# A change to a kernel

A Trainium2 kernel in raw Bass. Each change is traced through the code before it is run; then its result is given, and at the end why.

## The inputs

From the reference program:

~~~python
kernel_name = 'mk_decoder_postln_d4_seqx_r8_b44de6'
~~~

The reference program's inputs, by name, type and shape:

~~~text
x: float32 [4, 512, 128]
ctx_1024: float32 [4, 77, 128]
mask_1x1xSxS2_ik0: int32 [1, 1, 512, 77]
L0_attn_Wq: float32 [128, 128]
L0_attn_bq: float32 [128]
L0_attn_Wk: float32 [128, 128]
L0_attn_bk: float32 [128]
L0_attn_Wv: float32 [128, 128]
L0_attn_bv: float32 [128]
L0_attn_Wo: float32 [128, 128]
L0_attn_bo: float32 [128]
L0_xattn_Wk1: float32 [16, 128, 8]
L0_xattn_Wv1: float32 [16, 128, 8]
L0_xattn_Wq1: float32 [16, 128, 8]
L0_xattn_Wo1: float32 [128, 128]
L0_xattn_bo1: float32 [128]
L0_xattn_Wk2: float32 [16, 128, 8]
L0_xattn_Wv2: float32 [16, 128, 8]
L0_xattn_Wq2: float32 [16, 128, 8]
L0_xattn_Wo2: float32 [128, 128]
L0_xattn_bo2: float32 [128]
L0_xattn_Wf: float32 [128, 128]
L0_xattn_bf: float32 [128]
L0_xattn_g1: float32 [128]
L0_xattn_b1: float32 [128]
L0_xattn_g2: float32 [128]
L0_xattn_b2: float32 [128]
L0_xattn_g3: float32 [128]
L0_xattn_b3: float32 [128]
L0_ffn_w_int8: int32 [128, 128]
L0_ffn_weight_scale: float32 []
L0_ffn_bias: float32 [128]
L1_attn_Wq: float32 [128, 128]
L1_attn_bq: float32 [128]
L1_attn_Wk: float32 [128, 128]
L1_attn_bk: float32 [128]
L1_attn_Wv: float32 [128, 128]
L1_attn_bv: float32 [128]
L1_attn_Wo: float32 [128, 128]
L1_attn_bo: float32 [128]
L1_xattn_Wq: float32 [128, 128]
L1_xattn_bq: float32 [128]
L1_xattn_Wk: float32 [128, 128]
L1_xattn_bk: float32 [128]
L1_xattn_Wv: float32 [128, 128]
L1_xattn_bv: float32 [128]
L1_xattn_Wo: float32 [128, 128]
L1_xattn_bo: float32 [128]
L1_ffn_Wr: float32 [128, 8]
L1_ffn_br: float32 [8]
L1_ffn_W1: float32 [8, 128, 512]
L1_ffn_b1: float32 [8, 512]
L1_ffn_W2: float32 [8, 512, 128]
L1_ffn_b2: float32 [8, 128]
L2_attn_encoder_hidden_states: float32 [1, 256, 128]
L2_attn_scorer_logits: float32 [1, 256]
L2_attn_ln1_g: float32 [128]
L2_attn_ln1_b: float32 [128]
L2_attn_c_attn_w: float32 [128, 384]
L2_attn_c_attn_b: float32 [384]
L2_attn_attn_proj_w: float32 [128, 128]
L2_attn_attn_proj_b: float32 [128]
L2_attn_lnx_g: float32 [128]
L2_attn_lnx_b: float32 [128]
L2_attn_q_attn_w: float32 [128, 128]
L2_attn_q_attn_b: float32 [128]
L2_attn_x_kv_w: float32 [128, 256]
L2_attn_x_kv_b: float32 [256]
L2_attn_x_proj_w: float32 [128, 128]
L2_attn_x_proj_b: float32 [128]
L2_attn_ln2_g: float32 [128]
L2_attn_ln2_b: float32 [128]
L2_attn_fc_w: float32 [128, 512]
L2_attn_fc_b: float32 [512]
L2_attn_mlp_proj_w: float32 [512, 128]
L2_attn_mlp_proj_b: float32 [128]
L2_xattn_Wq: float32 [128, 128]
L2_xattn_bq: float32 [128]
L2_xattn_Wk: float32 [128, 128]
L2_xattn_bk: float32 [128]
L2_xattn_Wv: float32 [128, 128]
L2_xattn_bv: float32 [128]
L2_xattn_Wo: float32 [128, 128]
L2_xattn_bo: float32 [128]
L2_ffn_Wr: float32 [128, 16]
L2_ffn_br: float32 [16]
L2_ffn_W1: float32 [16, 128, 512]
L2_ffn_b1: float32 [16, 512]
L2_ffn_W2: float32 [16, 512, 128]
L2_ffn_b2: float32 [16, 128]
L3_attn_in_proj_weight: float32 [3072, 128]
L3_attn_in_proj_bias: float32 [3072]
L3_attn_out_proj_weight: float32 [128, 1024]
L3_attn_out_proj_bias: float32 [128]
L3_xattn_Wq: float32 [128, 128]
L3_xattn_bq: float32 [128]
L3_xattn_Wk: float32 [128, 128]
L3_xattn_bk: float32 [128]
L3_xattn_Wv: float32 [128, 128]
L3_xattn_bv: float32 [128]
L3_xattn_Wo: float32 [128, 128]
L3_xattn_bo: float32 [128]
L3_ffn_ws1: float32 [128, 128]
L3_ffn_bs1: float32 [128]
L3_ffn_ws2: float32 [128, 128]
L3_ffn_bs2: float32 [128]
L3_ffn_We1: float32 [31, 128, 128]
L3_ffn_Be1: float32 [31, 128]
L3_ffn_We2: float32 [31, 128, 128]
L3_ffn_Be2: float32 [31, 128]
L3_ffn_Wr: float32 [128, 31]
L3_ffn_br: float32 [31]
~~~

## The kernel

This version passes the check below. Parts that the changes do not touch are left out, as marked.

~~~python
from contextlib import ExitStack
import numpy as np
import concourse.bass as bass
from concourse import mybir
F32 = mybir.dt.float32
BF16 = mybir.dt.bfloat16
I32 = mybir.dt.int32
ALU = mybir.AluOpType
ACT = mybir.ActivationFunctionType
AX_X = mybir.AxisListType.X
P = 128
B, S, D = 4, 512, 128
QT = S // P
Q_SLOTS, K_SLOTS, C_SLOTS = 3, 2, 3
# ... lines 15 to 21 left out
HG = 4
MASKED = -(2.0 ** 100)
F1, FT1 = 512, 4
E1, E2, E3 = 8, 16, 32
K1, K2, K3 = 1, 2, 3
LH, LD = 16, 64
LP = LH * LD
BAND = [(kt, qt) for qt in range(QT) for kt in range(max(qt - 1, 0), min(qt + 2, QT))]
PACKED = (
    [("ident", P), ("rot", P), ("cos", S), ("sin", S), ("band", len(BAND) * P)]
    + [(f"{n}_{w}", D) for n in ("L0a", "L0s", "L0c", "L1a", "L1c", "L2s", "L2c", "L2x", "L3c")
       for w in ("wq", "wk", "wv", "wo")]
    + [(f"{n}_{w}", 1) for n in ("L0a", "L1a", "L1c", "L2s", "L2c", "L2x", "L3c") for w in ("bq", "bk")]
# ... lines 35 to 43 stand in the diff
    + [(f"{n}_bo", D) for n in ("L0a", "L0s", "L0c", "L1a", "L1c", "L2s", "L2c", "L2x", "L3c")]
    + [("bf", D), ("q8_b", D), ("mlp_b", D), ("br1", E1), ("br2", E2), ("br3", E3 - 1), ("scorer", SE)]
)
def offsets(names):
    at, out = 0, {}
# ... lines 49 to 53 left out
PACK_AT, PACK_W = offsets(PACKED)
ROW_AT, ROW_W = offsets(ROWS)
def since(eng, sem, n):
    if n > 0:
        eng.wait_ge(sem, n)
class Own:
    def __init__(self, eng, sem):
        self.eng, self.sem, self.n = eng, sem, 0
    def mark(self, ins):
        ins.then_inc(self.sem, 1)
        self.n += 1
    def wait(self):
        since(self.eng, self.sem, self.n)
class Stage:
    def __init__(self, nc, *names):
        self.nc, self.names = nc, names
    def __enter__(self):
        self.ctx = ExitStack()
        self.sems = [self.ctx.enter_context(self.nc.semaphore(n)) for n in self.names]
        self.block_ctx = ExitStack()
        self.block = self.block_ctx.enter_context(self.nc.Block())
        return self.block, *self.sems
    def __exit__(self, *e):
        self.block_ctx.__exit__(*e)
        if e[0] is None:
            numbers = sorted(s.num for s in self.sems)
            starts = [n for n in numbers if n - 1 not in numbers]
            ends = [n for n in numbers if n + 1 not in numbers]
            for first, last in zip(starts, ends):
                self.nc.gpsimd.sem_clear(range(first, last + 1))
            self.nc.all_engine_barrier()
        self.ctx.__exit__(*e)
        return False
# ... lines 87 to 89 left out
        self.masks, self.rope, self.bias, self.local, self.own_keys = masks, rope, bias, local, own_keys
        self.kn = min(nk, P)
        self.kt = (nk + P - 1) // P
        self.wide = self.kt > 1
# ... lines 94 to 116 left out
    def __init__(self, kind, u, att=None, post=None, dest=None, affine=None):
        self.kind, self.u, self.att, self.post, self.dest, self.affine = kind, u, att, post, dest, affine
# ... lines 119 to 126 left out
        self.at = []
# ... lines 128 to 157 left out
        if job.kind in ("load", "unload"):
# ... lines 159 to 185 left out
        first = 1 if job.kind == "quantized" else 0
# ... lines 187 to 225 left out
        begin = max(self.max_end, self.ready[u] + self.lead(job))
# ... lines 227 to 269 left out
        for i, (when, ends) in enumerate(self.exp_at):
# ... lines 271 to 289 left out
        before = self.before.get(job)
# ... lines 291 to 373 left out
        ring = K_SLOTS if job.att.wide else C_SLOTS
        same = [j for j in self.atts if j.att.wide == job.att.wide]
# ... lines 376 to 378 left out
        self.before, last = {}, {}
# ... lines 380 to 384 left out
        queue = sorted(self.at, key=lambda x: x[0:2])
        items = {item: self.needs(item) for _, _, item in queue}
        stream = {"max": None, "exp": None, "values": None}
        for _, _, item in queue:
# ... lines 389 to 393 left out
        self.order, self.use, self.roots = [], {}, {}
# ... lines 395 to 433 left out
def build(nc, io):
    ctx = ExitStack()
    with ctx:
        def sb(name, shape, dt=F32):
            return ctx.enter_context(nc.sbuf_tensor(name, shape, dt))
# ... lines 439 to 442 left out
        def col(name, a=0, b=None):
            at, width = PACK_AT[name]
            return pack[:, at + a:at + (width if b is None else b)]
        def row(name):
            at, width = ROW_AT[name]
            return rows[:, at:at + width]
        ident = col("ident")
        ones = sb("ones", [3, P], BF16)
        ident_bf = sb("ident_bf", [P, 2, P], BF16)
        masks_bf = sb("masks_bf", [P, 2, 6 * P], BF16)
        ctx_mask_q = sb("ctx_mask_q", [P, QT * SC], BF16)
# ... lines 454 to 459 stand in the diff
        hres = sb("hres", [P, B, QT, D])
# ... lines 461 to 464 left out
        work = sb("work", [P, 4, S])
# ... lines 466 to 470 left out
        o_raw = sb("o_raw", [P, S])
        probs = sb("probs", [P, 2, HG, S])
# ... lines 473 to 476 left out
        ot = sb("ot", [P, QT, D])
        oT = sb("oT", [P, S])
# ... lines 479 to 490 left out
        gates = sb("gates", [P, B, QT, 32])
        r1 = sb("r1", [P, QT])
        e_b2 = sb("e_b2", [32, 3, D])
        gatesT = work[0:32]
        experts = values[:].rearrange("p k t h e -> p (k t h e)").rearrange("p (r n) -> p r n", r=4)
        ring = experts.rearrange("p r n -> p (r n)")
# ... lines 497 to 502 left out
        hid = sb("hid", [P, FT1, S])
        psM = ps("psM", [P, 4, 512])
        psE = ps("psE", [P, 2, 512])
        psA = ps("psA", [P, 512])
        psB = ps("psB", [P, 512])
# ... lines 508 to 513 stand in the diff
            mask_k_i = work[0:SC, 1, :].bitcast(I32)
            w_q8_i = work[:, 2, 0:D].bitcast(I32)
            mask_f = hres[:].rearrange("p u t d -> p (u t d)")[:, 0:6 * P]
# ... lines 517 to 520 left out
            def _(sp):
                sp.dma_start(row_f, io["rows"]).then_inc(loads, 16)
                sp.dma_start(mask_f, io["masks"]).then_inc(loads, 16)
                sp.dma_start(mask_q_i, io["mask_q"]).then_inc(loads, 16)
# ... lines 525 to 532 left out
                for hb in range(2):
# ... lines 534 to 536 left out
                    for k in range(C_SLOTS):
                        sp.dma_start(kc_stack[64 * hb + R_BIAS:64 * hb + R_MAX, k],
                                     zeros_bf[:, 0:SC].unsqueeze(1).to_broadcast([3, H // 2, SC])).then_inc(zeroed, 16)
                sp.wait_ge(zeroed, 16 * 2 * (K_SLOTS + C_SLOTS))
                sp.wait_ge(halves_cast, 2)
                for both in (ident_bf, masks_bf):
                    for lo in (0, 64):
                        sp.dma_start(both[lo:lo + 64, 1, :], both[64 - lo:128 - lo, 0, :]).then_inc(rolled, 16)
                sp.wait_ge(row_parts, 1)
                sp.dma_start(rows[1:2, :], row_mid).then_inc(rolled, 16)
                sp.dma_start(rows[2:3, :], row_low).then_inc(rolled, 16)
                sp.wait_ge(rolled, 16 * 6)
                sp.wait_ge(loads, 16 * 12)
# ... lines 550 to 555 stand in the diff
                nc.gpsimd.memset(c_values[:], 0.0).then_inc(cast, 1)
                pool.wait_ge(cast, 5)
                nc.gpsimd.memset(c_values[0:SC], 1.0)
                nc.gpsimd.memset(gates[:], 1.0)
                nc.gpsimd.memset(ones[:], 1.0)
                nc.gpsimd.memset(half[:], -0.5)
            @block.scalar
            def _(act):
                act.wait_ge(loads, 16 * 12)
            @block.vector
            def _(dve):
                me = Own(dve, own)
                nc.vector.memset(values[:], 1.0)
# ... lines 569 to 574 stand in the diff
                nc.vector.tensor_scalar(ctx_mask_k[0:SC, :], mask_k_i, 0.0, MASKED, ALU.is_equal, ALU.mult)
# ... lines 576 to 598 left out
        def layer_norm(me, out, src, eps):
            n = src.shape[1]
            for t in range(n):
                last = nc.vector.bn_stats(stats[:, t, :], src[:, t, :])
                me.mark(last)
            me.wait()
            for t in range(n):
                me.mark(nc.vector.bn_aggr(mean_var[:, 0, t, :], stats[:, t, :]))
            me.wait()
            me.mark(nc.vector.tensor_scalar(var_eps[:, 0:n], mean_var[:, 0, 0:n, 1], eps, None, ALU.add))
            me.wait()
            inverse_root(me, rstd[:, 0:n], var_eps[:, 0:n])
            for t in range(n):
                me.mark(nc.vector.tensor_scalar(out[:, t, :], src[:, t, :], mean_var[:, 0, t, 0:1], rstd[:, t:t + 1],
                                                ALU.subtract, ALU.mult))
            me.wait()
        def turn(pe, out, src, n=QT):
            for t in range(n):
                last = nc.tensor.transpose(out[:, t * P:(t + 1) * P], src[:, t, :], ident)
            return last
# ... lines 619 to 641 left out
            return None
# ... lines 643 to 649 stand in the diff
                if c.wide:
# ... lines 651 to 655 left out
            for j in atts:
# ... lines 657 to 659 left out
                ring, like = (K_SLOTS if c.wide else C_SLOTS), [i for i in atts if i.att.wide == c.wide]
# ... lines 661 to 702 left out
            with Stage(nc, "max_scored", "max_taken", "exp_scored", "exp_taken", "pv_done", "x_full0", "x_full1",
# ... lines 704 to 956 left out
                def _(act):
                    for item in order:
# ... lines 959 to 988 left out
                        elif task == "rows_evac":
                            m = job
                            both = 2 * m.job.att.set_heads
                            src, free = wait_full(act, m, "rows")
                            if m.n >= 2:
                                act.wait_ge(rows_moved[m.n % 2], plan.sets[m.n - 2].moved)
                            nc.scalar.copy(max_rows[0:both, m.n % 2, :], src[0:both, :].bitcast(BF16)[:, 0:S])\
                                .then_inc(free, 1)
                        elif task == "o_copy":
                            e = job
                            b = use[e, "values"][0]
                            act.wait_ge(pv_done, e.key0 + e.job.att.kt)
# ... lines 1001 to 1006 stand in the diff
                        elif task == "turn_evac":
                            src, free = wait_full(act, job, "turn")
                            if turn_before[job]:
                                wait_full(act, turn_before[job], "out")
                            nc.scalar.copy(oT[:], src[:, :]).then_inc(free, 1)
                        elif task == "gelu":
                            f = item[2]
                            src, free = wait_full(act, job, "hidden", f)
# ... lines 1015 to 1339 left out
            def per_token(ap):
                return ap.unsqueeze(2).to_broadcast(wide)
# ... lines 1342 to 1348 left out
        def choose(me, top, lg, pr, pk, gt, per_token, iota):
# ... lines 1350 to 1355 left out
            for k in range(top):
# ... lines 1357 to 1372 left out
                if k < top - 1:
# ... lines 1374 to 1381 stand in the diff
            only_act = func != ACT.Relu
# ... lines 1383 to 1386 left out
            with Stage(nc, "w_loaded0", "w_loaded1", "w_loaded2", "w_loaded3", "r_full", "r_max", "r_exp", "g_ready", "b_full", "b_free", "a_full", "a_free",
# ... lines 1388 to 1390 left out
                w_loaded = [w_loaded0, w_loaded1, w_loaded2, w_loaded3]
# ... lines 1392 to 1398 left out
                def _(sp):
                    for n in range(J // per_slot):
                        since(sp, down, per_slot * (n - RING + 1))
                        sp.dma_start(experts[:, n % RING, :], io[weights][n % (n_exp // per_slot)])\
                            .then_inc(w_loaded[n % RING], 16)
                    if store is not None:
                        for u in range(B):
                            sp.wait_ge(x_done, u + 1)
                            sp.dma_start(store(u), xt[:, u:u + 1]).then_inc(stored, 16)
                        sp.wait_ge(stored, 16 * B)
# ... lines 1409 to 1412 left out
                def _(pe):
                    def up(j):
                        u = j // n_exp
                        n = j // per_slot
                        pe.wait_ge(w_loaded[n % RING], 16 * (n // RING + 1))
                        for f in range(ft):
                            n = ft * j + f
                            if only_act:
                                since(pe, act_h, n - 1)
                            elif n % 2 == 0:
                                since(pe, act_h, n // 2 - 1)
                            else:
                                since(pe, dve_h, n // 2 - 1)
                            nc.tensor.matmul(hidden_bank(n), w_of(j, True, f), xT[:, u, :], start=True, stop=True)\
                                .then_inc(h_full, 1)
                    def down_proj(j):
                        hidden_taken(pe, ft * (j + 1))
                        since(pe, taken, j - 1)
                        for t in range(QT):
                            for f in range(ft):
                                last = nc.tensor.matmul(psO[:, j % 2, t * P:(t + 1) * P],
                                                        probs[:, j % 2, f, t * P:(t + 1) * P], w_of(j, False, f),
                                                        start=f == 0, stop=f == ft - 1)
                        last.then_inc(down, 1)
# ... lines 1437 to 1458 left out
                    if store is None:
                        for u in range(B):
                            pe.wait_ge(x_done, u + 1)
                            since(pe, a_free, B + u)
                            turn(pe, psA, xt[:, u]).then_inc(a_full, 1)
                def hidden(eng, j, f):
                    u, n = j // n_exp, ft * j + f
                    e = j % n_exp
                    eng.wait_ge(h_full, n + 1)
                    if f < 2:
                        since(eng, down, j - 1)
                    return probs[:, j % 2, f, :], hidden_bank(n), col(b1, e * ft + f, e * ft + f + 1)
# ... lines 1471 to 1478 stand in the diff
                        for e in range(n_exp):
                            j = u * n_exp + e
                            for f in range(ft):
                                if only_act or (ft * j + f) % 2 == 0:
                                    out, src, bias = hidden(act, j, f)
                                    nc.scalar.activation(out, src, func, bias=bias).then_inc(act_h, 1)
                            if e == 0:
                                act.wait_ge(a_full, u + 1)
                                nc.scalar.copy(gatesT[0:n_exp, u, :], psA[0:n_exp, :]).then_inc(a_free, 1)
# ... lines 1488 to 1732 left out
                def _(pool):
                    me = Own(pool, own_pool3)
                    for item in order:
                        task, i = item[0:2]
                        if task == "add":
                            n = 4 * i + item[2]
                            pool.wait_ge(weighted, n + 1)
                            both = weighed[n % 2][:, :, 0:2, :]
                            me.mark(nc.gpsimd.tensor_tensor(both, both, weighed[n % 2][:, :, 2:4, :], ALU.add))
                            me.wait()
                            since(pool, projected, n - 2)
                            nc.gpsimd.tensor_tensor(summed[n % 3], weighed[n % 2][:, :, 0, :], weighed[n % 2][:, :, 1, :],
                                                    ALU.add).then_inc(added, 1)
                    pool.wait_ge(spread, 8 * QT)
                    nc.gpsimd.memset(q_stack[:], 1.0)
# ... lines 1748 to 1759 left out
        linear = {"linear": (col("wf"), row("bf")), "quantized": (w_q8[:], row("q8_b"))}
        segment(Plan([[
# ... lines 1762 to 1765 left out
            Job("linear", u, post="tail", dest=xt[:, u]),
# ... lines 1767 to 1774 stand in the diff
            Job("att", u, L2c, "inner2", yt[:, u], ("ln2_g", "ln2_b")),
# ... lines 1776 to 1782 stand in the diff
        ] for u in range(B)]), linear)
        moe_stage(3, E3, E3 - 1, K3, 1, ACT.Gelu, "experts3", 4, residuals=2,
                  store=lambda u: io["out"].rearrange("b (t p) d -> p b t d", p=P)[:, u:u + 1])
def kernel(**a):
# ... lines 1787 to 1796 left out
        hb, d, pr = m // 64, m // 8 % 8, m % 8
# ... lines 1798 to 1805 left out
    later = np.where(i[None, :] > i[:, None], MASKED, 0.0)
# ... lines 1807 to 1810 left out
    j = np.arange(S)
    dist = j[:, None] - j[None, :]
# ... lines 1813 to 1819 stand in the diff
    kv = a["L2_attn_x_kv_w"]
    cb, kb = a["L2_attn_c_attn_b"], a["L2_attn_x_kv_b"]
# ... lines 1822 to 1848 left out
    t["fc_b"] = a["L2_attn_fc_b"].reshape(FT1, P).T
# ... lines 1850 to 1857 stand in the diff
    t["l3_bv"] = a["L3_attn_in_proj_bias"][2 * LP:].reshape(LP // P, P).T
# ... lines 1859 to 1862 left out
    def experts(w1, w2):
# ... lines 1864 to 1869 stand in the diff
    mask = a["mask_1x1xSxS2_ik0"][0, 0]
    feature, local_j, head = np.arange(P)[:, None, None], np.arange(4)[None, :, None], np.arange(32)[None, None, :]
    sum_heads = (head == 2 * local_j + feature // LD).astype(f)
    arrays = {
# ... lines 1874 to 1878 left out
        "mask_q": mask.reshape(QT, P, SC).transpose(1, 0, 2).reshape(P, QT * SC),
# ... lines 1880 to 1887 stand in the diff
        "in_w": a["L3_attn_in_proj_weight"].T,
        "out_w": a["L3_attn_out_proj_weight"].T.reshape(LP // P, P, D).transpose(1, 0, 2),
        "sum_heads": sum_heads.reshape(P, 4 * 32),
        "spread_heads": np.tile(sum_heads.transpose(2, 1, 0), (4, 1, 1)).reshape(P, 4 * P),
# ... lines 1892 to 1894 left out
    io = {k: nc.dram_tensor(f"{k}_dram", v.shape, mybir.dt.from_np(v.dtype), kind="ExternalInput").ap()
          for k, v in arrays.items()}
    io["out"] = nc.dram_tensor("out_dram", (B, S, D), F32, kind="ExternalOutput").ap()
# ... lines 1898 to 1900 left out
~~~

## The check

Each version is built for the chip and then run in the instruction-level simulator with its race detector on. The run must end, and the outputs must be finite and agree with the reference within bounds. A version can fail by a data race, a semaphore race, a deadlock, NaN or inf, wrong values, a read of memory that it has not written, or a refusal by the build. The simulator fills memory that was never written with NaN and refuses most reads of bytes that still belong to an earlier tile. The race detector takes semaphore waits and drains, with what follows from them, as order. Queue order serves between TensorE's matmuls and transposes, except in the row-tile case below; on another engine it does not order a compute instruction's write after an earlier compute instruction's read, whatever the distance. It also counts as data races, when nothing orders them, two engines on one PSUM bank and 32-partition quadrant, reads included; two matmuls from different row tiles of one tiling mode into one bank and quadrant; and two Pool instructions in which different Q7 cores both read or both write the same 16 partitions, the cores being counted from each operand's start partition. A wait on an engine's compute instruction covers its earlier compute instructions. Most reads of SBUF or PSUM bytes last written under another tensor's name are refused, padding included.

## Change 1, to the kernel above

~~~diff
--- before.py
+++ after.py
@@ -35,9 +35,9 @@
     + [("wf", D), ("g1", 1), ("b1", 1), ("g2", D), ("b2", D), ("g3", D), ("b3", D), ("wscale", 1)]
     + [(f"{n}_{w}", 1) for n in ("ln1", "lnx", "ln2") for w in ("g", "b")]
     + [("fc", F1), ("fc_b", FT1), ("mlp", FT1 * D), ("enc", SE)]
-    + [("wr1", E1), ("wr2", E2), ("wr3", E3 - 1), ("e1_b1", E1 * FT1), ("e2_b1", E2 * FT1), ("e3_b1", E3)]
+    + [("wr1", E1), ("wr2", E2), ("wr3", E3 - 1), ("e3_b1", E3)]
     + [("l3_bq", LP // P), ("l3_bk", LP // P), ("l3_bv", LP // P), ("l3_bo", 1)]
-    + [("iota", 32)]
+    + [("iota", 48), ("ids", B * QT), ("lane", 1), ("dump1", 1), ("dump2", 1)]
 )
 ROWS = (
     [(f"{n}_bv", D) for n in ("L0a", "L1a", "L1c", "L2s", "L2c", "L2x", "L3c")]
@@ -454,6 +454,10 @@
         ctx_mask_k = sb("ctx_mask_k", [P, S], BF16)
         zeros_bf = sb("zeros_bf", [3, S], BF16)
         w_q8 = sb("w_q8", [P, D])
+        earlier_bf = sb("earlier_bf", [P, 2, P], BF16)
+        picked_bf = sb("picked_bf", [P, (B * QT + 1) * E2], BF16)
+        slot_i = sb("slot_i", [P, K2, B * QT], I32)
+        y_slot = sb("y_slot", [P, 3, 1], I32)
         xt = sb("xt", [P, B, QT, D])
         xT = sb("xT", [P, B, S])
         yt = sb("yt", [P, B, QT, D])
@@ -508,6 +512,20 @@
         psO = psM[:, 2:4, :]
         loads = ctx.enter_context(nc.semaphore("loads"))
         loads3 = ctx.enter_context(nc.semaphore("loads3"))
+        cleared = ctx.enter_context(nc.semaphore("cleared"))
+        sorted_rows = [nc.dram_tensor(f"sorted{li}", ((B * QT * top + n_exp - 1) * P, D + 2), F32, kind="Internal").ap()
+                       for li, n_exp, top in ((1, E1, K1), (2, E2, K2))]
+        CLEARS = 5
+        def clear_sorted_rows():
+            zeros = hid[:].rearrange("p a s -> p (a s)")
+            n = 0
+            for rows_of_stage in sorted_rows:
+                to = rows_of_stage.rearrange("(p r) w -> p (r w)", p=P)
+                for a in range(0, to.shape[1], FT1 * S):
+                    b = min(a + FT1 * S, to.shape[1])
+                    nc.scalar.dma_start(to[:, a:b], zeros[:, 0:b - a]).then_inc(cleared, 16)
+                    n += 1
+            assert n == CLEARS
         with Stage(nc, "cast", "zeroed", "halves_cast", "rolled", "row_parts", "own") as (
                 block, cast, zeroed, halves_cast, rolled, row_parts, own):
             mask_q_i = work[:, 0, 0:QT * SC].bitcast(I32)
@@ -550,6 +568,7 @@
             @block.gpsimd
             def _(pool):
                 nc.gpsimd.memset(zeros_bf[:], 0.0).then_inc(cast, 1)
+                nc.gpsimd.memset(hid[:], 0.0)
                 nc.gpsimd.memset(k_stack[:], 1.0).then_inc(cast, 1)
                 nc.gpsimd.memset(kc_stack[:], 1.0).then_inc(cast, 1)
                 nc.gpsimd.memset(q_stack[:], 1.0).then_inc(cast, 1)
@@ -569,6 +588,8 @@
                 me.mark(nc.vector.memset(ctx_mask_k[:], 0.0))
                 dve.wait_ge(loads, 16 * 12)
                 nc.vector.tensor_copy(ident_bf[:, 0, :], ident).then_inc(halves_cast, 1)
+                nc.vector.tensor_scalar(earlier_bf[:, 0, :], mask_f[:, 0:P], 0.0, None, ALU.is_lt)
+                nc.vector.memset(earlier_bf[:, 1, :], 1.0)
                 nc.vector.tensor_copy(masks_bf[:, 0, :], mask_f).then_inc(halves_cast, 1)
                 nc.vector.tensor_scalar(ctx_mask_q[:], mask_q_i, 0.0, MASKED, ALU.is_equal, ALU.mult)
                 me.wait()
@@ -643,7 +664,7 @@
         def flat(ap):
             return ap.rearrange("p t d -> p (t d)")
         bias_kept = [False] * K_SLOTS
-        def segment(plan, weights):
+        def segment(plan, weights, meanwhile=None):
             order, use = plan.order, plan.use
             def k_side(job):
                 c = job.att
@@ -1001,6 +1022,8 @@
                             if e.n:
                                 wait_full(act, plan.groups[e.n - 1], "gather")
                             nc.scalar.copy(o_raw[:], x_bank[b][:, :]).then_inc(x_free[b], 1)
+                            if meanwhile is not None and e.n == 0:
+                                meanwhile()
                         elif task == "turn_evac" and job.kind == "quantized":
                             src, free = wait_full(act, job, "turn")
                             nc.scalar.copy(xT[:, job.u, :], src[:, :]).then_inc(free, 1)
@@ -1374,8 +1397,374 @@
                     me.mark(nc.vector.scalar_tensor_tensor(out=pr, in0=pk, scalar=-4.0, in1=pr, op0=ALU.mult,
                                                            op1=ALU.add))
                 me.wait()
+        def routed_experts(li, n_exp, top, weights, ahead=None):
+            G = B * QT
+            NT = G * top + n_exp - 1
+            RW = D + 2
+            WIDE = 2 * FT1 * P + FT1
+            W_SLOTS, X_SLOTS, Y_SLOTS = 5, 3, 3
+            LAST_ROW = top * B * S
+            sorted_x = sorted_rows[li - 1]
+            by_token = nc.dram_tensor(f"by_token{li}", (LAST_ROW + P, D), F32, kind="Internal").ap()
+            def words(tile, a, *shape):
+                n = int(np.prod(shape))
+                names = " ".join("abc"[0:len(shape)])
+                sizes = {k: v for k, v in zip("abc", shape)}
+                return tile[:, a:a + n].rearrange(f"p ({names}) -> p {names}", **sizes)
+            probs_f = probs[:].rearrange("p a h s -> p (a h s)")
+            hid_f, work_f = (t[:].rearrange("p a s -> p (a s)") for t in (hid, work))
+            hres_f = hres[:].rearrange("p u t d -> p (u t d)")
+            ot_f = ot[:].rearrange("p t d -> p (t d)")
+            rows_of = [words(probs_f, 0, G, RW), words(ring, 0, G, RW)][0:top]
+            late = G * RW + 32
+            w_slot = [hid_f[:, 0:WIDE], work_f[:, 0:WIDE], ring[:, late:late + WIDE], ring[:, 0:WIDE],
+                      ring[:, WIDE:2 * WIDE]]
+            x_in = words(work_f, WIDE, X_SLOTS, RW)
+            hidden = words(probs_f, G * RW, 2, FT1, P)
+            x_turned = words(probs_f, G * RW + 2 * FT1 * P, 2, P)
+            y_out = words(probs_f, G * RW + 2 * FT1 * P + 2 * P, Y_SLOTS, D)
+            lg, pr = words(o_raw, 0, G, n_exp), words(o_raw, 256, G, n_exp)
+            picks = [words(ot_f, 256 * j, G, n_exp) for j in range(2)]
+            tmp, rank = words(oT, 0, G, n_exp), words(oT, 256, G, n_exp)
+            grid, chosen = words(hres_f, 0, NT, n_exp), words(hres_f, NT * n_exp, NT, n_exp)
+            at = [2 * NT * n_exp]
+            def small(n):
+                at[0] += n
+                return hres_f[:, at[0] - n:at[0]]
+            count, tiles, begin, base = (small(n_exp) for _ in range(4))
+            ends = [small(16 + n_exp) for _ in range(2)]
+            expert_f, valid, first_tile = (small(NT) for _ in range(3))
+            expert_i, keep_i, dump_i = (small(NT).bitcast(I32) for _ in range(3))
+            peak_r, sum_r, first_r = (small(G) for _ in range(3))
+            gatesT = xT[0:32]
+            gate_all = gates[:].rearrange("p u t e -> p (u t) e")[:, :, 0:n_exp]
+            wide = [P, G, n_exp]
+            table = [P, NT, n_exp]
+            def per_token(ap):
+                return ap.unsqueeze(2).to_broadcast(wide)
+            def id_of(rows_i):
+                return rows_i.bitcast(I32)[..., D + 1:D + 2]
+            with Stage(nc, "logits_full", "r_max", "r_exp", "copied", "picked", "ranked", "placeable", "placed", "listed",
+                       "g_full", "g_taken", "b_full", "b_taken", "w_loaded0", "w_loaded1", "w_loaded2", "w_loaded3",
+                       "w_loaded4", "x_loaded0", "x_loaded1", "x_loaded2", "t_full", "t_taken", "ua_full", "uv_full",
+                       "act_h", "dve_h", "down", "y_ready", "y_sent0", "y_sent1", "y_sent2", "y_back0", "y_back1",
+                       "y_back2", "y_back3", "x_done", "x_full", "x_free", "own") as (
+                           block, logits_full, r_max, r_exp, copied, picked, ranked, placeable, placed, listed,
+                           g_full, g_taken, b_full, b_taken, w_loaded0, w_loaded1, w_loaded2, w_loaded3,
+                           w_loaded4, x_loaded0, x_loaded1, x_loaded2, t_full, t_taken, ua_full, uv_full,
+                           act_h, dve_h, down, y_ready, y_sent0, y_sent1, y_sent2, y_back0, y_back1,
+                           y_back2, y_back3, x_done, x_full, x_free, own):
+                w_loaded = [w_loaded0, w_loaded1, w_loaded2, w_loaded3, w_loaded4]
+                x_loaded = [x_loaded0, x_loaded1, x_loaded2]
+                y_sent = [y_sent0, y_sent1, y_sent2]
+                y_back = [y_back0, y_back1, y_back2, y_back3]
+                def wait_loaded(eng, sems, i):
+                    eng.wait_ge(sems[i % len(sems)], 16 * (i // len(sems) + 1))
+                @block.sync
+                def _(sp):
+                    sp.wait_ge(cleared, 16 * CLEARS)
+                    sp.wait_ge(listed, 1)
+                    for i in range(NT):
+                        e = sp.value_load(expert_i[0:1, i:i + 1], min_val=0, max_val=n_exp - 1)
+                        since(sp, down, i - W_SLOTS + 1)
+                        if i == 3:
+                            sp.wait_ge(placed, 16 * G * top)
+                        sp.dma_start(w_slot[i % W_SLOTS], io[weights][bass.ds(e, 1)].rearrange("o p w -> p (o w)"))\
+                            .then_inc(w_loaded[i % W_SLOTS], 16)
+                        if i == 2:
+                            sp.wait_ge(placed, 16 * G * top)
+                        for n in (range(3) if i == 2 else (i,) if i > 2 else ()):
+                            since(sp, t_full, n - X_SLOTS + 1)
+                            since(sp, y_ready, n - X_SLOTS + 1)
+                            sp.dma_start(x_in[:, n % X_SLOTS], sorted_x[n * P:(n + 1) * P, :])\
+                                .then_inc(x_loaded[n % X_SLOTS], 16)
+                    sp.wait_ge(b_taken, B)
+                    for i in range(NT - Y_SLOTS, NT):
+                        wait_loaded(sp, y_sent, i)
+                    for u in range(B):
+                        for j in range(top):
+                            first = j * B * S + u * S
+                            to = hres[:, u] if j == 0 else xT[:, u].rearrange("p (t d) -> p t d", d=D)
+                            sp.dma_start(to, by_token[first:first + S, :].rearrange("(t p) d -> p t d", p=P))\
+                                .then_inc(y_back[u], 16)
+                @block.tensor
+                def _(pe):
+                    out = psA[:, 0:G * n_exp]
+                    nc.tensor.matmul(out.rearrange("p (g e) -> p g e", e=n_exp), ones[0:3, :],
+                                     row(f"br{li}").unsqueeze(1).to_broadcast([3, G, n_exp]), start=True, stop=False)
+                    for g in range(G):
+                        last = nc.tensor.matmul(out[:, g * n_exp:(g + 1) * n_exp],
+                                                xT[:, g // QT, g % QT * P:(g % QT + 1) * P], col(f"wr{li}"),
+                                                start=False, stop=g == G - 1)
+                    last.then_inc(logits_full, 1)
+                    pe.wait_ge(picked, 1)
+                    out = psB[:, 0:(G + 1) * n_exp]
+                    nc.tensor.matmul(out, earlier_bf[:, 0, :], picked_bf[:, 0:(G + 1) * n_exp], start=True, stop=False)
+                    for g in range(G):
+                        last = nc.tensor.matmul(
+                            out[:, (g + 1) * n_exp:(G + 1) * n_exp].rearrange("p (g e) -> p g e", e=n_exp),
+                            earlier_bf[:, 1, :],
+                            picked_bf[:, g * n_exp:(g + 1) * n_exp].unsqueeze(1).to_broadcast([P, G - g, n_exp]),
+                            start=False, stop=g == G - 1)
+                    last.then_inc(ranked, 1)
+                    pe.wait_ge(picked, 2)
+                    for u in range(B):
+                        for t in range(QT):
+                            last = nc.tensor.transpose(psM[0:n_exp, u, t * P:(t + 1) * P], gates[:, u, t, 0:n_exp], ident)
+                        last.then_inc(g_full, 1)
+                    for u in range(B):
+                        pe.wait_ge(g_taken, u + 1)
+                        since(pe, b_taken, u - 1)
+                        for t in range(QT):
+                            last = nc.tensor.matmul(psE[:, u % 2, t * P:(t + 1) * P], gatesT[0:n_exp, u, t * P:(t + 1) * P],
+                                                    e_b2[0:n_exp, li - 1, :], start=True, stop=True)
+                        last.then_inc(b_full, 1)
+                    def turned(i):
+                        wait_loaded(pe, x_loaded, i)
+                        since(pe, t_taken, i - 1)
+                        nc.tensor.transpose(psE[:, i % 2, 0:P], x_in[:, i % X_SLOTS, 0:D], ident).then_inc(t_full, 1)
+                    def up(i):
+                        wait_loaded(pe, w_loaded, i)
+                        pe.wait_ge(t_taken, i + 1)
+                        since(pe, act_h, i - 1)
+                        since(pe, dve_h, i - 1)
+                        w = w_slot[i % W_SLOTS]
+                        for f in range(FT1):
+                            last = nc.tensor.matmul(psM[:, 2 * (i % 2) + f // 2, f % 2 * P:(f % 2 + 1) * P],
+                                                    w[:, f * P:(f + 1) * P], x_turned[:, i % 2], start=True, stop=True)
+                            if f == 1:
+                                last.then_inc(ua_full, 1)
+                        last.then_inc(uv_full, 1)
+                    def down_proj(i):
+                        pe.wait_ge(act_h, i + 1)
+                        pe.wait_ge(dve_h, i + 1)
+                        since(pe, y_ready, i - 1)
+                        w = w_slot[i % W_SLOTS]
+                        out = (psA, psB)[i % 2][:, 0:D]
+                        for f in range(FT1):
+                            last = nc.tensor.matmul(out, hidden[:, i % 2, f, :], w[:, (FT1 + f) * P:(FT1 + f + 1) * P],
+                                                    start=f == 0, stop=f == FT1 - 1)
+                        last.then_inc(down, 1)
+                    pe.wait_ge(b_taken, B)
+                    pe.wait_ge(placeable, 1)
+                    turned(0)
+                    turned(1)
+                    up(0)
+                    for i in range(NT):
+                        if i + 2 < NT:
+                            turned(i + 2)
+                        if i + 1 < NT:
+                            up(i + 1)
+                        down_proj(i)
+                    for u in range(B):
+                        pe.wait_ge(x_done, u + 1)
+                        since(pe, x_free, u - 1)
+                        turn(pe, psE[:, u % 2, :], xt[:, u]).then_inc(x_full, 1)
+                @block.scalar
+                def _(act):
+                    for j in range(top):
+                        nc.scalar.copy(rows_of[j][:, :, 0:D], xt[:].rearrange("p u t d -> p (u t) d")).then_inc(copied, 1)
+                    act.wait_ge(r_max, 1)
+                    nc.scalar.activation(lg, lg, ACT.Exp).then_inc(r_exp, 1)
+                    act.wait_ge(logits_full, 1)
+                    for u in range(B):
+                        act.wait_ge(g_full, u + 1)
+                        nc.scalar.copy(gatesT[0:n_exp, u, :], psM[0:n_exp, u, :]).then_inc(g_taken, 1)
+                    if ahead is not None:
+                        ahead()
+                    def turned(i):
+                        act.wait_ge(t_full, i + 1)
+                        since(act, uv_full, i - 1)
+                        nc.scalar.copy(x_turned[:, i % 2], psE[:, i % 2, 0:P]).then_inc(t_taken, 1)
+                    turned(0)
+                    for i in range(NT):
+                        if i + 1 < NT:
+                            turned(i + 1)
+                        act.wait_ge(ua_full, i + 1)
+                        since(act, down, i - 1)
+                        for f in range(2):
+                            last = nc.scalar.activation(hidden[:, i % 2, f, :], psM[:, 2 * (i % 2), f * P:(f + 1) * P],
+                                                        ACT.Relu, bias=w_slot[i % W_SLOTS][:, 2 * FT1 * P + f:2 * FT1 * P + f + 1])
+                        last.then_inc(act_h, 1)
+                    for u in range(B):
+                        act.wait_ge(x_full, u + 1)
+                        nc.scalar.copy(xT[:, u, :], psE[:, u % 2, :]).then_inc(x_free, 1)
+                @block.vector
+                def _(dve):
+                    me = Own(dve, own)
+                    for j in range(top):
+                        nc.vector.tensor_scalar(id_of(rows_of[j]).rearrange("p g o -> p (g o)"), col("ids"),
+                                                float(j * B * S), None, ALU.add)
+                    for pad in ends:
+                        nc.vector.memset(pad, 0.0)
+                    me.mark(nc.vector.memset(picked_bf[:, G * n_exp:(G + 1) * n_exp], 0.0))
+                    dve.wait_ge(logits_full, 1)
+                    src = psA[:, 0:G * n_exp].rearrange("p (g e) -> p g e", e=n_exp)
+                    iota = col("iota", 0, n_exp).unsqueeze(1).to_broadcast(wide)
+                    me.mark(nc.vector.tensor_reduce(peak_r, src, AX_X, ALU.max))
+                    me.wait()
+                    me.mark(nc.vector.tensor_tensor(lg, src, per_token(peak_r), ALU.subtract))
+                    me.wait()
+                    dve.sem_inc(r_max, 1)
+                    dve.wait_ge(r_exp, 1)
+                    me.mark(nc.vector.tensor_reduce(sum_r, lg, AX_X, ALU.add))
+                    me.wait()
+                    me.mark(nc.vector.reciprocal(sum_r, sum_r))
+                    me.wait()
+                    me.mark(nc.vector.tensor_tensor(pr, lg, per_token(sum_r), ALU.mult))
+                    me.wait()
+                    for j in range(top):
+                        gate = rows_of[j][:, :, D]
+                        me.mark(nc.vector.tensor_reduce(gate, pr, AX_X, ALU.max))
+                        me.wait()
+                        me.mark(nc.vector.tensor_tensor(tmp, pr, per_token(gate), ALU.not_equal))
+                        me.wait()
+                        me.mark(nc.vector.scalar_tensor_tensor(out=tmp, in0=tmp, scalar=64.0, in1=iota, op0=ALU.mult,
+                                                               op1=ALU.add))
+                        me.wait()
+                        me.mark(nc.vector.tensor_reduce(first_r, tmp, AX_X, ALU.min))
+                        me.wait()
+                        me.mark(nc.vector.tensor_tensor(picks[j], iota, per_token(first_r), ALU.is_equal))
+                        me.wait()
+                        if j < top - 1:
+                            me.mark(nc.vector.scalar_tensor_tensor(out=pr, in0=picks[j], scalar=-4.0, in1=pr, op0=ALU.mult,
+                                                                   op1=ALU.add))
+                            me.wait()
+                    both = picked_bf[:, 0:G * n_exp].rearrange("p (g e) -> p g e", e=n_exp)
+                    if top == 1:
+                        me.mark(nc.vector.tensor_copy(both, picks[0]))
+                    else:
+                        me.mark(nc.vector.tensor_tensor(both, picks[0], picks[1], ALU.add))
+                    me.wait()
+                    dve.sem_inc(picked, 1)
+                    me.mark(nc.vector.tensor_tensor(gate_all, picks[0], per_token(rows_of[0][:, :, D]), ALU.mult))
+                    if top == 2:
+                        me.mark(nc.vector.tensor_tensor(tmp, picks[1], per_token(rows_of[1][:, :, D]), ALU.mult))
+                        me.wait()
+                        me.mark(nc.vector.tensor_tensor(gate_all, gate_all, tmp, ALU.add))
+                    me.wait()
+                    dve.sem_inc(picked, 1)
+                    dve.wait_ge(ranked, 1)
+                    within = psB[:, 0:G * n_exp].rearrange("p (g e) -> p g e", e=n_exp)
+                    me.mark(nc.vector.tensor_copy(count, psB[:, G * n_exp:(G + 1) * n_exp]))
+                    me.wait()
+                    me.mark(nc.vector.tensor_scalar(tiles, count, P / 2 - 0.5, 1.0 / P, ALU.add, ALU.mult))
+                    me.wait()
+                    me.mark(nc.vector.tensor_scalar(tiles, tiles, 12582912.0, None, ALU.add))
+                    me.wait()
+                    me.mark(nc.vector.tensor_scalar(tiles, tiles, -12582912.0, None, ALU.add))
+                    me.wait()
+                    me.mark(nc.vector.tensor_copy(ends[0][:, 16:16 + n_exp], tiles))
+                    me.wait()
+                    a, b, s = ends[0], ends[1], 1
+                    while s < n_exp:
+                        me.mark(nc.vector.tensor_tensor(b[:, 16:16 + n_exp], a[:, 16:16 + n_exp],
+                                                        a[:, 16 - s:16 - s + n_exp], ALU.add))
+                        me.wait()
+                        a, b, s = b, a, 2 * s
+                    end = a[:, 16:16 + n_exp]
+                    me.mark(nc.vector.tensor_tensor(begin, end, tiles, ALU.subtract))
+                    me.wait()
+                    me.mark(nc.vector.tensor_scalar(base, begin, float(P), None, ALU.mult))
+                    me.wait()
+                    me.mark(nc.vector.tensor_tensor(rank, within, base.unsqueeze(1).to_broadcast(wide), ALU.add))
+                    me.wait()
+                    for j in range(top):
+                        me.mark(nc.vector.tensor_tensor(tmp, picks[j], rank, ALU.mult))
+                        me.wait()
+                        me.mark(nc.vector.tensor_reduce(first_r, tmp, AX_X, ALU.add))
+                        me.wait()
+                        me.mark(nc.vector.tensor_copy(slot_i[:, j, :], first_r))
+                        me.wait()
+                        dve.sem_inc(placeable, 1)
+                    tile_no = col("iota", 0, NT)
+                    me.mark(nc.vector.tensor_tensor(grid, end.unsqueeze(1).to_broadcast(table),
+                                                    tile_no.unsqueeze(2).to_broadcast(table), ALU.is_le))
+                    me.wait()
+                    me.mark(nc.vector.tensor_reduce(expert_f, grid, AX_X, ALU.add))
+                    me.wait()
+                    me.mark(nc.vector.tensor_scalar(expert_f, expert_f, float(n_exp - 1), None, ALU.min))
+                    me.wait()
+                    me.mark(nc.vector.tensor_copy(expert_i, expert_f))
+                    me.wait()
+                    dve.sem_inc(listed, 1)
+                    me.mark(nc.vector.tensor_tensor(chosen, col("iota", 0, n_exp).unsqueeze(1).to_broadcast(table),
+                                                    expert_f.unsqueeze(2).to_broadcast(table), ALU.is_equal))
+                    me.wait()
+                    me.mark(nc.vector.tensor_tensor(grid, chosen, count.unsqueeze(1).to_broadcast(table), ALU.mult))
+                    me.wait()
+                    me.mark(nc.vector.tensor_reduce(valid, grid, AX_X, ALU.add))
+                    me.wait()
+                    me.mark(nc.vector.tensor_tensor(grid, chosen, begin.unsqueeze(1).to_broadcast(table), ALU.mult))
+                    me.wait()
+                    me.mark(nc.vector.tensor_reduce(first_tile, grid, AX_X, ALU.add))
+                    me.wait()
+                    me.mark(nc.vector.tensor_tensor(first_tile, first_tile, tile_no, ALU.subtract))
+                    me.wait()
+                    me.mark(nc.vector.scalar_tensor_tensor(out=valid, in0=first_tile, scalar=float(P), in1=valid,
+                                                           op0=ALU.mult, op1=ALU.add))
+                    me.wait()
+                    me.mark(nc.vector.tensor_scalar(valid, valid, col("lane"), None, ALU.is_gt))
+                    me.wait()
+                    nc.vector.tensor_scalar(keep_i, valid, -1.0, None, ALU.mult)
+                    me.mark(nc.vector.tensor_scalar(dump_i, valid, 1.0, col(f"dump{top}"), ALU.subtract, ALU.mult))
+                    me.wait()
+                    for u in range(B):
+                        dve.wait_ge(b_full, u + 1)
+                        nc.vector.tensor_tensor(flat(yt[:, u]), psE[:, u % 2, :], flat(xt[:, u]), ALU.add)\
+                            .then_inc(b_taken, 1)
+                    def finished(i):
+                        dve.wait_ge(down, i + 1)
+                        if i >= Y_SLOTS:
+                            wait_loaded(dve, y_sent, i - Y_SLOTS)
+                        x_row = x_in[:, i % X_SLOTS]
+                        to = y_slot[:, i % Y_SLOTS, :]
+                        me.mark(nc.vector.tensor_tensor(to, x_row.bitcast(I32)[:, D + 1:D + 2], keep_i[:, i:i + 1],
+                                                        ALU.bitwise_and))
+                        nc.vector.tensor_scalar(y_out[:, i % Y_SLOTS], (psA, psB)[i % 2][:, 0:D], x_row[:, D:D + 1],
+                                                None, ALU.mult)
+                        me.wait()
+                        me.mark(nc.vector.tensor_tensor(to, to, dump_i[:, i:i + 1], ALU.bitwise_or))
+                        me.wait()
+                        dve.sem_inc(y_ready, 1)
+                    for i in range(NT):
+                        dve.wait_ge(uv_full, i + 1)
+                        since(dve, down, i - 1)
+                        for f in range(2, FT1):
+                            last = nc.vector.tensor_scalar(hidden[:, i % 2, f, :],
+                                                           psM[:, 2 * (i % 2) + 1, (f - 2) * P:(f - 1) * P],
+                                                           w_slot[i % W_SLOTS][:, 2 * FT1 * P + f:2 * FT1 * P + f + 1], 0.0,
+                                                           ALU.add, ALU.max)
+                        last.then_inc(dve_h, 1)
+                        if i >= 1:
+                            finished(i - 1)
+                    finished(NT - 1)
+                    for u in range(B):
+                        dve.wait_ge(y_back[u], 16 * top)
+                        me.mark(nc.vector.tensor_tensor(flat(hres[:, u]), flat(hres[:, u]), flat(yt[:, u]), ALU.add))
+                        me.wait()
+                        if top == 2:
+                            me.mark(nc.vector.tensor_tensor(flat(hres[:, u]), flat(hres[:, u]), xT[:, u, :], ALU.add))
+                            me.wait()
+                        layer_norm(me, xt[:, u], hres[:, u], 1e-5)
+                        dve.sem_inc(x_done, 1)
+                @block.gpsimd
+                def _(pool):
+                    pool.wait_ge(cleared, 16 * CLEARS)
+                    pool.wait_ge(copied, top)
+                    for j in range(top):
+                        pool.wait_ge(placeable, j + 1)
+                        for g in range(G):
+                            nc.gpsimd.indirect_dma_start(
+                                sorted_x, bass.IndirectOffsetOnAxis(ap=slot_i[:, j, g:g + 1], axis=0),
+                                rows_of[j][:, g, :], None).then_inc(placed, 16)
+                    for i in range(NT):
+                        pool.wait_ge(y_ready, i + 1)
+                        nc.gpsimd.indirect_dma_start(
+                            by_token, bass.IndirectOffsetOnAxis(ap=y_slot[:, i % Y_SLOTS, :], axis=0),
+                            y_out[:, i % Y_SLOTS], None).then_inc(y_sent[i % Y_SLOTS], 16)
         def moe_stage(li, n_exp, n_routed, top, ft, func, weights, per_slot, store=None,
-                      residuals=1, ahead=None):
+                      residuals=1):
             b1 = f"e{li}_b1"
             J = B * n_exp
             RING = 4
@@ -1471,8 +1860,6 @@
                 @block.scalar
                 def _(act):
                     for u in range(B):
-                        if u == 1 and ahead is not None:
-                            ahead()
                         act.wait_ge(r_max, u + 1)
                         nc.scalar.activation(logits[:, :, 0:n_routed], logits[:, :, 0:n_routed], ACT.Exp)\
                             .then_inc(r_exp, 1)
@@ -1767,8 +2154,8 @@
             Job("quantized", u, post="std", dest=xt[:, u]),
             Job("att", u, L1a, "std", xt[:, u]),
             Job("att", u, L1c, "std", xt[:, u]),
-        ] for u in range(B)]), linear)
-        moe_stage(1, E1, E1, K1, FT1, ACT.Relu, "experts1", 1)
+        ] for u in range(B)]), linear, meanwhile=clear_sorted_rows)
+        routed_experts(1, E1, K1, "experts1")
         segment(Plan([[
             Job("norm", u, post="norm", dest=yt[:, u], affine=("ln1_g", "ln1_b")),
             Job("att", u, L2s, "inner", yt[:, u], ("lnx_g", "lnx_b")),
@@ -1776,7 +2163,7 @@
             Job("mlp", u, post="mlp", dest=xt[:, u]),
             Job("att", u, L2x, "std", xt[:, u]),
         ] for u in range(B)]), linear)
-        moe_stage(2, E2, E2, K2, FT1, ACT.Relu, "experts2", 1, ahead=load_group_weights)
+        routed_experts(2, E2, K2, "experts2", ahead=load_group_weights)
         group_attention()
         segment(Plan([[
             Job("att", u, L3c, "std", xt[:, u]),
@@ -1813,7 +2200,7 @@
     local = np.where(np.abs(dist) <= 3, np.exp(-dist.astype(f) ** 2 / f(2.0 * 0.4 ** 2)), 0.0).astype(f)
     local = (1.0 - 0.6) * (local / (local.sum(-1, keepdims=True) + 1e-10))
     t["band"] = np.concatenate([local[q * P:(q + 1) * P, k * P:(k + 1) * P].T for k, q in BAND], 1)
-    t["iota"] = np.tile(np.arange(32), (P, 1))
+    t["iota"] = np.tile(np.arange(48), (P, 1))
     def heads(w):
         return w.transpose(1, 0, 2).reshape(D, D)
     c = a["L2_attn_c_attn_w"]
@@ -1850,8 +2237,9 @@
     t["mlp"] = a["L2_attn_mlp_proj_w"].reshape(FT1, P, D).transpose(1, 0, 2).reshape(P, FT1 * D)
     t["enc"] = a["L2_attn_encoder_hidden_states"][0].T
     t["wr1"], t["wr2"], t["wr3"] = a["L1_ffn_Wr"], a["L2_ffn_Wr"], a["L3_ffn_Wr"]
-    t["e1_b1"] = a["L1_ffn_b1"].reshape(E1 * FT1, P).T
-    t["e2_b1"] = a["L2_ffn_b1"].reshape(E2 * FT1, P).T
+    t["lane"] = np.arange(P)[:, None]
+    t["ids"] = t["lane"] + P * np.arange(B * QT)[None, :]
+    t["dump1"], t["dump2"] = -(B * S + t["lane"]), -(2 * B * S + t["lane"])
     t["e3_b1"] = np.concatenate([a["L3_ffn_Be1"], a["L3_ffn_bs1"][None]]).T
     t["l3_bq"] = a["L3_attn_in_proj_bias"][0:LP].reshape(LP // P, P).T
     t["l3_bk"] = a["L3_attn_in_proj_bias"][LP:2 * LP].reshape(LP // P, P).T
@@ -1864,6 +2252,8 @@
         n, _, hidden = w1.shape
         w2 = w2.reshape(n, hidden // P, P, D).transpose(0, 2, 1, 3).reshape(n, P, hidden)
         return np.concatenate([w1, w2], 2)
+    def with_bias(w, b1):
+        return np.concatenate([w, b1.reshape(len(w), -1, P).transpose(0, 2, 1)], 2)
     e_b2 = np.zeros((32, 3, D), f)
     e_b2[0:E1, 0], e_b2[0:E2, 1] = a["L1_ffn_b2"], a["L2_ffn_b2"]
     e_b2[0:E3, 2] = np.concatenate([a["L3_ffn_Be2"], a["L3_ffn_bs2"][None]])
@@ -1880,8 +2270,8 @@
         "mask_k": mask.T,
         "w_q8": a["L0_ffn_w_int8"].T,
         "e_b2": e_b2,
-        "experts1": experts(a["L1_ffn_W1"], a["L1_ffn_W2"]),
-        "experts2": experts(a["L2_ffn_W1"], a["L2_ffn_W2"]),
+        "experts1": with_bias(experts(a["L1_ffn_W1"], a["L1_ffn_W2"]), a["L1_ffn_b1"]),
+        "experts2": with_bias(experts(a["L2_ffn_W1"], a["L2_ffn_W2"]), a["L2_ffn_b1"]),
         "experts3": np.concatenate([experts(a["L3_ffn_We1"], a["L3_ffn_We2"]),
                                     experts(a["L3_ffn_ws1"][None], a["L3_ffn_ws2"][None])])
         .reshape(E3 // 4, 4, P, 2 * P).transpose(0, 2, 1, 3).reshape(E3 // 4, P, 8 * P),
~~~

### Trace

1. Hunks in order.
- PACKED drops e1_b1 and e2_b1, widens iota to 48, adds ids, lane, dump1, dump2.
- New SBUF: earlier_bf, picked_bf, slot_i, y_slot.
- New semaphore `cleared`, DRAM tensors sorted1 and sorted2, and five clearing DMAs out of hid.
- Setup: Pool memset of hid; DVE writes of earlier_bf.
- segment gains `meanwhile`, called on the scalar queue after the `e.n == 0` o_copy.
- routed_experts is new: probs, ring (values), hid, work, hres, o_raw, ot, oT, xT, all PSUM, 41 semaphores.
- moe_stage loses `ahead`; two calls are replaced.
- Host arrays: iota, lane, ids, dumps, and experts with bias columns.

2. Clears. sorted1 has (16+7)·128 rows of 130, so 2990 words per partition: 2 DMAs. sorted2 has 47·130 = 6110: 3 DMAs. The sum is 5 = CLEARS. The memset of hid is ordered by the setup barrier. The only printed writer of hid afterwards is `w_slot[0]`, behind `sp.wait_ge(cleared, 16 * CLEARS)`; Pool waits the same before scattering. Whether setup stages row_f inside hid is in left-out lines.

3. Do the views fit? For li=2: hres takes 2·47·16 = 1504, +64, +64, +141, +141, +48 = 1962 of 2048. probs takes 2080+1024+256+384 = 3744 of 4096. work takes 1028+390 = 1418 of 2048. In ring, slots 3 and 4 cover 0–2056 and slot 2 covers 2112–3140, so slot 2 clears rows_of[1] (0–2080). Slots 3 and 4 do overlap rows_of[1]; `if i == 3: sp.wait_ge(placed, ...)` precedes their loads. picked_bf needs 17·16 = 272, its exact width.

4. Logits and picks. The bias matmul starts psA and 16 matmuls add to their columns. DVE waits logits_full. The chain not_equal·64+iota, min, is_equal picks the first maximum; the second round subtracts 4. Every dependent pair has mark and wait. ACT's Exp sits between r_max and r_exp.

5. Ranks. `start=True` covers all (G+1)·n_exp columns of psB, block G being zeros from the memset. Group g then adds its totals to blocks g+1..G, so block G ends as the count. `earlier_bf[:, 0, :]` is one where mask_f is negative; if that block is the causal mask or its transpose, the rank is a distinct 0..c−1 either way. Its packing is left out.

6. Tiles. count 0 gives 0.496→0; 1 gives 0.504→1; 128 gives 1.496→1; 129 gives 1.504→2. The sum is at most 16·top+n_exp−1 = NT. The prefix loop uses shifts 1,2,4(,8) against 16 zero columns. Past the end the expert clips to the last one and count+128·(begin−tile) is ≤ 0, so valid is 0. keep is −1 or 0; dump is 0 or LAST_ROW+lane. Slots and ids are well below 2^24, so exact.

7. Pipeline, first trips. PE: turned 0, turned 1, up 0; i=0: turned 2, up 1, down 0. SP loads weights 0–2, waits placed, loads x 0–2. Middle trip: turned(i+2) needs x i+2, which needs y_ready ≥ i, meaning finished(i−1); DVE reaches that after uv_full i+1, from up(i) issued in the previous trip. Weight i waits down ≥ i−4. The last trips skip turned and up, then DVE calls finished(NT−1). No cycle appears.

8. Reuse. psM banks 2(i%2) and 2(i%2)+1 are held by act_h and dve_h ≥ i−1. ACT reads the first bank while PE writes the second. x_turned is held by uv_full, hidden by down, psA and psB by y_ready ≥ i−1. down(0) writes psA after the logits were read (`picked`), and down(1) writes psB after `placeable`, which follows the rank read. psE is free after b_taken 4.

9. Is finished() short a mark? The y_out `tensor_scalar` carries none, but the later OR is marked and waited before `dve.sem_inc(y_ready, 1)`, and that wait covers earlier DVE instructions. y_slot and y_out reuse waits y_sent of i−3. keep_i, unmarked, precedes a marked dump_i.

10. gatesT now lies in xT. The router reads xT; ACT overwrites it after logits_full. by_token's second half lands in xT after b_taken 4, and ACT's final copies follow x_done. hres is overwritten by the read-back only after the last three y_sent, hence after all uses of keep_i, dump_i and expert_i.

11. by_token: do two scatters touch the same rows? Within one, dump rows differ by lane, so the indices are unique as the Trainium skill's DMA page demands. Across tiles they repeat: with 23 tiles and about 20 used, trailing tiles all write rows LAST_ROW+lane. Scatter i+1 waits y_sent of i−2 only, so neighbours are in flight together. That is a real unordered write pair, and the skill says DMAs on one queue are not ordered. Those rows are never read back: the reads cover first:first+S below LAST_ROW. The values cannot suffer; the remaining question is whether the detector resolves data-dependent rows. The 16 or 32 unordered scatters into sorted_x are disjoint by value only, so a detector taking the whole tensor would object there first. The printed lines do not settle how indirect rows are tracked.

12. Unwritten reads. Every by_token row below LAST_ROW gets one token's write. sorted rows are zeroed, so padding has zero x, gate and id. Index words travel as bits through DMA and are read through an I32 view.

13. Operand legality. bitwise ops run on int32 tensors on DVE; Pool touches no PSUM and issues only DMAs; indices are [128,1] int32. `sp.value_load` runs 23+47 times unrolled; register supply is not shown.

14. Removed parts. e1_b1 and e2_b1 lose their users, since moe_stage remains only for li=3. Biases come from columns 1024–1027 of each slot, matching with_bias. moe_stage's use of the widened iota is left out; with 31 routed experts it already needed a slice of 32. Where load_group_weights writes is left out, and so is what restores the ones in values after ring use; the replaced stages also used the whole ring.

15. Weighing. Arithmetic, slot reuse and waits close on the printed lines, and no deadlock appears. The riskiest access is the by_token scatter; `dve.wait_ge` on y_sent closes its source reuse, while its dump rows remain an unordered write of bytes nobody reads. A data race there ranks first among possible failures, then a wrong value from an unseen restore. The forecast is a pass, with real doubt over the dump rows.

Verdict before the run: it passes the check (chance of passing: 62 in 100).

### Result

The version failed with a data race.

~~~text
RaceCondition: Single-core race (core 0)
WRITE(by_token1) without proper synchronization with prior op WRITE(by_token1) that updates y_sent0 to 64, but this WRITE only waited on y_sent0 >= 48. Both are SDMA packets (numbered per (queue, engine) ring, over the whole run, in the order their producers registered them): prior is packet #25 on SWDGE queue 0 (qPoolDynamic) engine 10; current is packet #26 on SWDGE queue 0 (qPoolDynamic) engine 10: same ring (engine 10), but no packet from #25 up to (not including) #26 carries DMB or WB, and a bit on the later packet itself orders nothing before it. Remedy: DMB or WB on the earlier packet ( [cut]
Prior Instruction I-17163 :  PL DMACopy out=[dt.float32@by_token1_set:[[128, 2176], [1, 128]]] in=[dt.float32@probs_set+3360:[[4096, 128], [1, 128]], dt.int32@y_slot_set:[[3, 128], [1, 1]], R[Pool_last_index_17161]] queue=qPoolDynamic mode=Copy oob_is_err=True cce_op=AluOpType.bypass single_packet=False ant_dge_precooked=False  update:S[y_sent0]+=16
Current Instruction I-17167 :  PL DMACopy out=[dt.float32@by_token1_set:[[128, 2176], [1, 128]]] in=[dt.float32@probs_set+3488:[[4096, 128], [1, 128]], dt.int32@y_slot_set+1:[[3, 128], [1, 1]], R[Pool_last_index_17165]] queue=qPoolDynamic mode=Copy oob_is_err=True cce_op=AluOpType.bypass single_packet=False ant_dge_precooked=False  update:S[y_sent1]+=16
~~~

## Trying a fix

Step 11 found this: the dump rows of by_token1 repeat across tiles. y_sent0 reaching 64 marks scatter 9; scatter 10, which updates y_sent1, follows only scatter 6 there (48). Each tile needs dump rows of its own, which keeps three scatters in flight. The remedy's text is cut.

~~~diff
--- before.py
+++ after.py
@@ -1406,5 +1406,5 @@
             LAST_ROW = top * B * S
             sorted_x = sorted_rows[li - 1]
-            by_token = nc.dram_tensor(f"by_token{li}", (LAST_ROW + P, D), F32, kind="Internal").ap()
+            by_token = nc.dram_tensor(f"by_token{li}", (LAST_ROW + NT * P, D), F32, kind="Internal").ap()
             def words(tile, a, *shape):
                 n = int(np.prod(shape))
@@ -1708,5 +1708,8 @@
                     me.wait()
                     nc.vector.tensor_scalar(keep_i, valid, -1.0, None, ALU.mult)
-                    me.mark(nc.vector.tensor_scalar(dump_i, valid, 1.0, col(f"dump{top}"), ALU.subtract, ALU.mult))
+                    me.mark(nc.vector.tensor_scalar(first_tile, tile_no, -float(P), col(f"dump{top}"), ALU.mult, ALU.add))
+                    me.wait()
+                    me.mark(nc.vector.scalar_tensor_tensor(out=dump_i, in0=valid, scalar=1.0, in1=first_tile,
+                                                           op0=ALU.subtract, op1=ALU.mult))
                     me.wait()
                     for u in range(B):
~~~

Tile i now dumps to LAST_ROW + 128i + lane, so no two scatters share a row. The largest index is 4096 + 47·128 − 1 = 10111, exact in fp32 and inside the enlarged tensor. first_tile is dead once valid is formed, so hres needs no more space. The first scatters passed unflagged, which suggests that rows are tracked by value. The main doubt is the second routed stage and load_group_weights, whose destinations are left out and which the stop may have hidden. Chance of passing: 77 in 100.

The patched version stopped with an error in the simulator.

~~~text
RuntimeError: Attempt to update semaphore #172 w_loaded0 but it's being used by a software dma
~~~

### A second try, on top of the first

The first try's cause was right and its race is gone; the simulator now stops on a fault that it hid. Semaphore #172, now w_loaded0, counts as used by a software DMA. In routed_experts, w_loaded0 takes only SP DMAs. The change's Pool scatters, which are software DMAs, increment placed and y_sent0 to y_sent2, and those are Stage semaphores: `sem_clear` zeroes their numbers at exit, and a later Stage draws them again. Likely #172 is one of those four, drawn again for w_loaded0 of the second routed stage or of moe_stage; the message names neither. The clear evidently does not lift the mark. The four need numbers that nothing else draws. Holding them for the whole kernel, beside `cleared`, supplies that; unreset, their counts must run on into stage 2, from 256 placed and 23 sent.

~~~diff
--- before.py
+++ after.py
@@ -514,4 +514,6 @@
         loads3 = ctx.enter_context(nc.semaphore("loads3"))
         cleared = ctx.enter_context(nc.semaphore("cleared"))
+        placed = ctx.enter_context(nc.semaphore("placed"))
+        y_sent = [ctx.enter_context(nc.semaphore(f"y_sent{k}")) for k in range(3)]
         sorted_rows = [nc.dram_tensor(f"sorted{li}", ((B * QT * top + n_exp - 1) * P, D + 2), F32, kind="Internal").ap()
                        for li, n_exp, top in ((1, E1, K1), (2, E2, K2))]
@@ -1405,4 +1407,6 @@
             W_SLOTS, X_SLOTS, Y_SLOTS = 5, 3, 3
             LAST_ROW = top * B * S
+            sent_before = 0 if li == 1 else G * K1 + E1 - 1
+            placed_all = 16 * G * (top if li == 1 else K1 + top)
             sorted_x = sorted_rows[li - 1]
             by_token = nc.dram_tensor(f"by_token{li}", (LAST_ROW + NT * P, D), F32, kind="Internal").ap()
@@ -1445,17 +1449,16 @@
             def id_of(rows_i):
                 return rows_i.bitcast(I32)[..., D + 1:D + 2]
-            with Stage(nc, "logits_full", "r_max", "r_exp", "copied", "picked", "ranked", "placeable", "placed", "listed",
+            with Stage(nc, "logits_full", "r_max", "r_exp", "copied", "picked", "ranked", "placeable", "listed",
                        "g_full", "g_taken", "b_full", "b_taken", "w_loaded0", "w_loaded1", "w_loaded2", "w_loaded3",
                        "w_loaded4", "x_loaded0", "x_loaded1", "x_loaded2", "t_full", "t_taken", "ua_full", "uv_full",
-                       "act_h", "dve_h", "down", "y_ready", "y_sent0", "y_sent1", "y_sent2", "y_back0", "y_back1",
+                       "act_h", "dve_h", "down", "y_ready", "y_back0", "y_back1",
                        "y_back2", "y_back3", "x_done", "x_full", "x_free", "own") as (
-                           block, logits_full, r_max, r_exp, copied, picked, ranked, placeable, placed, listed,
+                           block, logits_full, r_max, r_exp, copied, picked, ranked, placeable, listed,
                            g_full, g_taken, b_full, b_taken, w_loaded0, w_loaded1, w_loaded2, w_loaded3,
                            w_loaded4, x_loaded0, x_loaded1, x_loaded2, t_full, t_taken, ua_full, uv_full,
-                           act_h, dve_h, down, y_ready, y_sent0, y_sent1, y_sent2, y_back0, y_back1,
+                           act_h, dve_h, down, y_ready, y_back0, y_back1,
                            y_back2, y_back3, x_done, x_full, x_free, own):
                 w_loaded = [w_loaded0, w_loaded1, w_loaded2, w_loaded3, w_loaded4]
                 x_loaded = [x_loaded0, x_loaded1, x_loaded2]
-                y_sent = [y_sent0, y_sent1, y_sent2]
                 y_back = [y_back0, y_back1, y_back2, y_back3]
                 def wait_loaded(eng, sems, i):
@@ -1469,9 +1472,9 @@
                         since(sp, down, i - W_SLOTS + 1)
                         if i == 3:
-                            sp.wait_ge(placed, 16 * G * top)
+                            sp.wait_ge(placed, placed_all)
                         sp.dma_start(w_slot[i % W_SLOTS], io[weights][bass.ds(e, 1)].rearrange("o p w -> p (o w)"))\
                             .then_inc(w_loaded[i % W_SLOTS], 16)
                         if i == 2:
-                            sp.wait_ge(placed, 16 * G * top)
+                            sp.wait_ge(placed, placed_all)
                         for n in (range(3) if i == 2 else (i,) if i > 2 else ()):
                             since(sp, t_full, n - X_SLOTS + 1)
@@ -1481,5 +1484,5 @@
                     sp.wait_ge(b_taken, B)
                     for i in range(NT - Y_SLOTS, NT):
-                        wait_loaded(sp, y_sent, i)
+                        wait_loaded(sp, y_sent, sent_before + i)
                     for u in range(B):
                         for j in range(top):
@@ -1720,5 +1723,5 @@
                         dve.wait_ge(down, i + 1)
                         if i >= Y_SLOTS:
-                            wait_loaded(dve, y_sent, i - Y_SLOTS)
+                            wait_loaded(dve, y_sent, sent_before + i - Y_SLOTS)
                         x_row = x_in[:, i % X_SLOTS]
                         to = y_slot[:, i % Y_SLOTS, :]
@@ -1766,5 +1769,5 @@
                         nc.gpsimd.indirect_dma_start(
                             by_token, bass.IndirectOffsetOnAxis(ap=y_slot[:, i % Y_SLOTS, :], axis=0),
-                            y_out[:, i % Y_SLOTS], None).then_inc(y_sent[i % Y_SLOTS], 16)
+                            y_out[:, i % Y_SLOTS], None).then_inc(y_sent[(sent_before + i) % Y_SLOTS], 16)
         def moe_stage(li, n_exp, n_routed, top, ft, func, weights, per_slot, store=None,
                       residuals=1):
~~~

No Stage can draw the scatters' four semaphores now, so no other update meets the mark. placed ends at 256 + 512 = 768; y_sent is indexed by a running scatter number from 23, so each wait still names the scatter three tiles back. Four fewer numbers in the routed stages, four more held elsewhere: the total is a small risk. Larger ones are a software DMA on a left-out stage's semaphore, and the destinations of load_group_weights in the second stage. Chance of passing: 70 in 100.

The patched version passed the check.

The runs confirm both faults: own dump rows ended the race, and four kernel-long semaphores ended the stop at #172. The patched version was not run on a chip. It ends both with no wait added between scatters. It costs one more Vector instruction with its own mark and wait, spare DRAM rows and four semaphores held throughout. The second try's "each wait" fits only the waits in `finished`; the sync engine's waits name the last three scatters, as before. No run shows which earlier semaphore had been #172, nor whether all four had to leave the `Stage`; the second try's "likely" stays an inference. The runs do not show either whether a chip would meet a fault there.

## Why change 1 failed

Two DMA writes on one ring are not ordered by the ring alone; a completion wait between them orders them. That rule stands in the message and on the Trainium skill's DMA page. At least 16 tiles are used for 2048 tokens, so the message's pair are used tiles, and they can share only a padding lane's row. Before the change the two stages used `moe_stage` without a `store`; its printed lines send no result to DRAM for them and hold no scatter.

The second fault has its own rule, inferred from the simulator's message and the passing run: a semaphore that a software DMA increments may not later serve another kind of update with only a `sem_clear` between. `Stage` frees its numbers at exit for a later `Stage`, and `sem_clear` resets a value, not that use.

On a chip the order of these writes is open too, but the read-back `by_token[first:first + S, :]` ends at `LAST_ROW`, so by the code no value suffers from this pair; only the checker objects.

The trace in hindsight. Step 11 found the pair: "a real unordered write pair". It then set it aside because "the values cannot suffer" and because tracking of indirect rows seemed unsettled. The check counts two unordered writes of the same memory as a race, DRAM included, read later or not. The rows coincide under either kind of tracking: a whole-tensor detector and a row-resolving one must both object. That dilemma was on the page and should have made the forecast in step 15 a failure.

Step 11 also looked mainly to the trailing tiles; the padding of two experts' last tiles suffices where those tiles are at most two scatters apart. The patched version keeps the row-disjoint `sorted_x` scatters with no wait between them and passes, so the detector does not take the whole tensor there.

No step asked what happens to the scatters' semaphore numbers once a `Stage` ends, which is where the second fault lay. Step 1's 41 semaphores are 40.

To carry over. When scatters in flight together send discarded lanes to a shared dump row, treat the overlap as a data race even if nobody reads the row: look for a completion wait between them or for rows distinct per scatter. Then check that no later stage draws the semaphores of software DMAs for another use.
